# A change to a kernel

A Trainium2 kernel in raw Bass. Each change is traced through the code before it is run; then its result is given, and at the end why.

## The inputs

From the reference program:

~~~python
kernel_name = 'mk_xattn_ffn_d2_seqx_r4_e4c340'
~~~

The reference program's inputs, by name, type and shape:

~~~text
x: float32 [2, 512, 1024]
ctx_4096: float32 [2, 1024, 1024]
L0_xattn_x1_scale: float32 [1]
L0_xattn_x1_zp: float32 [1]
L0_xattn_x2_scale: float32 [1]
L0_xattn_x2_zp: float32 [1]
L0_ffn_gate_w: float32 [8, 1024]
L0_ffn_base_w: float32 [1024, 1024]
L0_ffn_base_b: float32 [1024]
L0_ffn_lora_A: float32 [8, 16, 1024]
L0_ffn_lora_B: float32 [8, 1024, 16]
L1_ffn_lora_A: float32 [8, 16, 1024]
L1_ffn_lora_B: float32 [8, 1024, 16]
L1_ffn_W: float32 [1024, 1024]
L1_ffn_bias: float32 [1024]
L1_ffn_lora_weights: float32 [8]
~~~

## The kernel

This version passes the check below. Parts that the changes do not touch are left out, as marked.

~~~python
from contextlib import ExitStack
import concourse.bass as bass
from concourse import mybir
F32 = mybir.dt.float32
F16 = mybir.dt.float16
BF16 = mybir.dt.bfloat16
I32 = mybir.dt.int32
ALU = mybir.AluOpType
ACT = mybir.ActivationFunctionType
AX = mybir.AxisListType
RMAX = bass.bass_isa.ReduceOp.max
P = 128
B = 2
S = 512
D = 1024
SK = 1024
TB = S // P
NT = B * TB
KT = D // P
HALF = 512
NBLK = KT * 2
# ... lines 22 to 24 left out
NAG = ER + E
EPS = 1e-5
ROUND = 12582912.0
# ... lines 28 to 34 stand in the diff
 K_BASE, K_GATE, K_LORA, K_SIG0, K_SIG1, K_NSIG0, K_NSIG1, K_PV0, K_PV1, K_BASE4, K_LORA4,
 K_END) = range(25)
class Chain:
    def __init__(self, engine, sem):
        self.engine, self.sem, self.n, self.loop = engine, sem, 0, None
    def add(self, instruction):
        instruction.then_inc(self.sem, 1)
        self.n += 1
    def then(self, instruction):
        self.add(instruction)
        self.engine.wait_ge(self.sem, self.value())
# ... lines 46 to 57 left out
def program(nc, x, ctx_n, ctx_t, prm, gate_t, base_t, base_b, a0_t, b0_t, w_t, bias4, a1_t, b1_t,
            coef, const, out):
    with ExitStack() as stack:
        def sb(name, shape, dt):
            return stack.enter_context(nc.sbuf_tensor(name, shape, dt))
        def sem(name):
            return stack.enter_context(nc.semaphore(name))
        xs = sb("xs", [P, NT * D], F32)
        slot = {n: sb(f"slot_{n}", [P, KT * D], F32) for n in "ABCD"}
        bias = sb("bias", [P, D], F32)
        ag = sb("ag", [P, 2, KT * NAG], F16)
        lb = sb("lb", [P, 2, D], F16)
        hT = sb("hT", [P, 2, 2, D], F16)
        hf = sb("hf", [P, D], F32)
        pf = sb("pf", [P, D], F32)
        ring = sb("ring", [P, 4, HALF], F32)
        lora_f = sb("lora_f", [P, KT * NAG + D], F32)
        identf = sb("identf", [P, P + E], F32)
        identb = sb("identb", [P, P], BF16)
        ones = sb("ones", [P, P], BF16)
        k_ = sb("k_", [P, K_END], F32)
        mx = sb("mx", [P, C_END], F32)
        mg = sb("mg", [P, C_END], F32)
        up = sb("up", [P, C_END], F32)
        down = sb("down", [P, C_END], F32)
        m8 = sb("m8", [P, KT], F32)
        m8b = sb("m8b", [P, KT], F32)
        bn = sb("bn", [P, 2, 6], F32)
# ... lines 86 to 92 stand in the diff
        ge = sb("ge", [P, 5, E], F32)
        sm = sb("sm", [P, 4], F32)
        scr = sb("scr", [P, 1], F32)
        scr2 = sb("scr2", [P, 1], F32)
        sc_pv = sb("sc_pv", [P, 1], F32)
        slot16 = {n: slot[n][:].bitcast(F16) for n in "ABCD"}
        slotb = slot["C"][:].bitcast(BF16)
        q2 = [slotb[:, b * KT * D:(b + 1) * KT * D] for b in range(B)]
# ... lines 101 to 103 left out
        q1n = [slot["D"][:, 0:D // 2].bitcast(BF16), lora_f[:, 2 * P:2 * P + D // 2].bitcast(BF16)]
# ... lines 105 to 107 left out
        ps = stack.enter_context(nc.psum_tensor("ps", [P, 8, HALF], F32))
        def banks(a, n=2):
            return ps[:, a:a + n, :].rearrange("p a b -> p (a b)")
        T_BANK, ACC_BANK, LOW_BANK, LOWT_BANK, LORA_BANK = 0, 2, 4, 5, 6
        PT_BANK, PV_BANK = 4, 6
        ld_const = sem("ld_const")
        ld_x = [sem(f"ld_x{i}") for i in range(NT)]
        ld_ctx = [[sem(f"ld_ctx{b}_{k}") for k in range(KT)] for b in range(B)]
        ld_base = [sem(f"ld_base{k}") for k in range(KT)]
# ... lines 117 to 121 left out
        q_stats = sem("q_stats")
        q_relu = sem("q_relu")
# ... lines 124 to 136 left out
        maxed = sem("maxed")
        allmax = sem("allmax")
        scaled = sem("scaled")
        cut_hi = sem("cut_hi")
        cut_lo = sem("cut_lo")
        stats = sem("stats")
# ... lines 143 to 169 left out
        CUT_BASE = CUT_LORA + NBLK
        CUT_T0 = CUT_BASE + NBLK
        CUT_N0 = CUT_T0 + NBLK
        CUT_N1 = CUT_N0 + NBLK
        CUT_T1 = CUT_N1 + NBLK
# ... lines 175 to 181 stand in the diff
            return lnp[:, bass.ds(t * 2 + j, 1)]
        def kc(c):
            return k_[:, c:c + 1]
        block = stack.enter_context(nc.Block())
        @block.sync
        def _(sp):
# ... lines 188 to 190 left out
            sp.dma_start(identf[:], const).then_inc(ld_const, 16)
            def load_x(t):
                sp.dma_start(xs[:, t * D:(t + 1) * D], rows(x, t)).then_inc(ld_x[t], 16)
# ... lines 194 to 208 stand in the diff
            sp.dma_start(lora_f[:, KT * P:KT * NAG].rearrange("p (k e) -> p k e", k=KT),
                         gate_t.rearrange("(k p) e -> p k e", p=P)).then_inc(ld_lora, 16)
            sp.dma_start(lora_f[:, KT * NAG:KT * NAG + D], b0_t).then_inc(ld_lora, 16)
            for k in range(KT):
                sp.dma_start(slot["A"][:, k * D:(k + 1) * D], rows(base_t, k)).then_inc(ld_base[k], 16)
            sp.dma_start(bias[:], base_b.partition_broadcast(P)).then_inc(ld_bias, 16)
            for t in range(TB, NT):
                load_x(t)
            sp.wait_ge(cut_hi, CUT_BASE)
            sp.wait_ge(cut_lo, CUT_BASE)
            for k in range(KT):
                load_ctx(1, k, "A")
            def stream_ctx_t(b, first):
                with sp.Fori(0, 4) as g:
                    for r in range(4):
                        sp.wait_ge(cut_lo, g * 4 + (first + r - 3))
                        sp.dma_start(ring[:, r, :],
                                     ctx_t[bass.ds(g * (2 * P) + (b * D + (r // 2) * P), P),
                                           (r % 2) * HALF:(r % 2 + 1) * HALF]).then_inc(ld_ring[r], 16)
# ... lines 228 to 230 left out
            sp.dma_start(bias[:], bias4.partition_broadcast(P)).then_inc(ld_bias, 16)
# ... lines 232 to 238 left out
            for k in range(KT):
                sp.dma_start(slot["C"][:, k * D:(k + 1) * D], rows(w_t, k)).then_inc(ld_w, 16)
# ... lines 241 to 245 left out
        def _(pool):
            def center(b, n):
                m = b * NBLK + n
                pool.wait_ge(q2_round, m + 1)
                nc.gpsimd.tensor_scalar(q2[b][:, n * HALF:(n + 1) * HALF], ring[:, n % 4, :],
                                        -(ROUND + 128.0), 1.0, ALU.add, ALU.mult).then_inc(q2_ready, 1)
            def add_column_term(b, j):
# ... lines 253 to 255 left out
                nc.gpsimd.tensor_tensor(xt(t), xt(t), cbias, ALU.add).then_inc(x_col, 1)
            def add_bias(t, s):
                pool.wait_ge(h_ready, s + 1)
                nc.gpsimd.tensor_tensor(xt(t), xt(t), bias[:], ALU.add).then_inc(x_biased, 1)
            def reduce(n, a, z):
                pool.wait_ge(maxed, n)
                nc.gpsimd.partition_all_reduce(mg[:, a:z], mx[:, a:z], P, RMAX).then_inc(allmax, 1)
            for n in range(NBLK):
# ... lines 264 to 270 stand in the diff
            add_bias(2, 2)
            for n in range(NBLK // 2):
                center(1, n)
            add_bias(3, 3)
            for n in range(NBLK // 2, NBLK):
# ... lines 276 to 285 stand in the diff
        @block.scalar
        def _(act):
# ... lines 288 to 299 stand in the diff
                if t >= 1:
# ... lines 301 to 306 stand in the diff
                nc.scalar.activation(xs[:, t * D:(t + 1) * D], xs[:, t * D:(t + 1) * D], ACT.Identity,
                                     bias=adj[:, j:j + 1]).then_inc(x_shifted, 1)
            def ctx_relu(b, n):
                m = b * NBLK + n
                act.wait_ge(ld_ctx[b][n // 2], 16)
                if n >= 4:
                    act.wait_ge(q2_ready, m - 3)
                elif b == 1 and n == 0:
                    act.wait_ge(x_col, TB)
                nc.scalar.activation(ring[:, n % 4, :], slot["BA"[b]][:, n * HALF:(n + 1) * HALF],
                                     ACT.Relu, scale=kc(K_R2), bias=kc(K_Z2)).then_inc(q2_relu, 1)
            def column_term(b):
                act.wait_ge(col_summed, b + 1)
                nc.scalar.activation(cbias, banks(T_BANK), ACT.Identity,
                                     scale=kc(K_GAMMA)).then_inc(col_ready, 1)
            def norm(t, need):
                act.wait_ge(stats, need)
                nc.scalar.activation(hf[:], xt(t), ACT.Identity, scale=param(t, 0),
                                     bias=param(t, 1)).then_inc(h_ready, 1)
            def turn_hi(s, side):
                for c in range(2):
                    act.wait_ge(h_turned, s * 2 + (1 + c))
                    nc.scalar.activation(hT[:, side, 0, c * HALF:(c + 1) * HALF],
                                         ps[:, T_BANK + c, :], ACT.Copy).then_inc(hT_hi, 1)
            def low_hi(n):
                act.wait_ge(lw_turned, n + 1)
                nc.scalar.activation(lwT[:, 0:P], ps[:, LOWT_BANK, 0:P], ACT.Copy,
                                     scale=LOWSCALE).then_inc(lwT_hi, 1)
            def gate(n):
                act.wait_ge(gate_gap, n + 1)
                nc.scalar.activation(gt[:, 4:5], gt[:, 3:4], ACT.Exp, scale=kc(K_GATE)).then_inc(gate_exp, 1)
            def cut(dst, src, col):
                nc.scalar.activation(dst, src, ACT.Copy, scale=up[:, col:col + 1]).then_inc(cut_hi, 1)
# ... lines 340 to 363 stand in the diff
            cut(ag[:, 0, :].rearrange("p (k c) -> p k c", k=KT)[:, :, ER:NAG],
                lora_f[:, KT * P:KT * NAG].rearrange("p (k c) -> p k c", k=KT), C_G)
            cut(lb[:, 0, :], lora_f[:, KT * NAG:KT * NAG + D], C_B)
            for half in range(2):
# ... lines 368 to 373 stand in the diff
                    turn_hi(t + 1, (t + 1) % 2)
                if t < TB - 2:
                    norm(t + 2, stats_of(t + 2))
                if t >= 2:
                    for n in range(4):
# ... lines 379 to 384 stand in the diff
                        ctx_relu(1, (t - 2) * 8 + n)
            column_term(1)
# ... lines 387 to 392 stand in the diff
                for i in range(2):
# ... lines 394 to 400 stand in the diff
                    low_hi(t)
            def attend(t, b, middle=None, last=None):
                s = t + NT
                act.wait_ge(max_ready, t + 1)
                nc.scalar.activation(pf[:], banks(ACC_BANK), ACT.Exp, scale=kc(K_SIG0 + b),
                                     bias=sm[:, 1:2], accum_out=sm[:, 2:3]).then_inc(p_ready, 1)
                turn_hi(s + 1, 0)
                norm((t + 2) % NT, t + (NT + 3))
                if middle:
                    middle(t)
                for c in range(2):
                    act.wait_ge(p_turned, t * 2 + (1 + c))
                    nc.scalar.activation(hT[:, 1, 0, c * HALF:(c + 1) * HALF], ps[:, PT_BANK + c, :],
                                         ACT.Copy, scale=TOP).then_inc(pT_hi, 1)
            def cut_n0(t):
                act.wait_ge(base_done, NT)
# ... lines 417 to 423 stand in the diff
            def cut_t1(t):
                for i in range(8):
                    act.wait_ge(ld_ring[i % 4], t * 32 + (16 * (4 + i // 4 + 1) - 64))
                    cut_block("A", (t - 2) * 8 + i, ring[:, i % 4, :], C_CTX1)
            def cut_w(t):
                for i in range(8):
# ... lines 430 to 436 stand in the diff
            attend(1, 0, cut_n1)
            act.wait_ge(cut_lo, CUT_N1)
            with act.Fori(2, TB) as t:
# ... lines 440 to 446 left out
            with act.Fori(0, NT // 2 - 1) as p:
                for i in range(2):
                    t = p * 2 + i
                    turn_hi(t + (2 * NT + 1), (i + 1) % 2)
                    norm(t + 2, t + (2 * NT + 3))
# ... lines 452 to 455 left out
        @block.vector
        def _(dve):
            ch = Chain(dve, dve_self)
# ... lines 459 to 489 stand in the diff
                V.tensor_scalar(pf[:], pf[:], 255.0, ROUND, ALU.min, ALU.add).then_inc(q_round, 1)
            def quant_turned(t):
                b, j = divmod(t, TB)
                bank = (LOW_BANK + j % 2) if b == 0 else LOW_BANK
                dve.wait_ge(q1_turned, t + 1)
                V.tensor_copy(q1T[b][:, j * D:(j + 1) * D],
                              ps[:, bank, :].bitcast(BF16)).then_inc(q1T_ready, 1)
            def ctx_round(b, n):
                dve.wait_ge(q2_relu, b * NBLK + n + 1)
                V.tensor_scalar(ring[:, n % 4, :], ring[:, n % 4, :], 255.0, ROUND, ALU.min,
                                ALU.add).then_inc(q2_round, 1)
            def quant_add(t):
                dve.wait_ge(q_acc, t + 1)
                dve.wait_ge(x_col, t + 1)
                bank = ACC_BANK if t % 2 == 0 else LORA_BANK
                V.scalar_tensor_tensor(out=xt(t), in0=banks(bank), scalar=kc(K_SS), in1=xt(t),
                                       op0=ALU.mult, op1=ALU.add).then_inc(x1_ready, 1)
                dve.wait_ge(x1_ready, t + 1)
# ... lines 508 to 521 stand in the diff
                                        None, ALU.bitwise_and))
                ch.then(V.tensor_scalar(mg[:, a:z], down[:, a:z], 2.0 ** -100, 2.0 ** 100,
                                        ALU.max, ALU.min))
                ch.then(V.reciprocal(mx[:, a:z], mg[:, a:z]))
                V.tensor_scalar(up[:, a:z], mx[:, a:z], TOP, None, ALU.mult)
                ch.then(V.tensor_scalar(down[:, a:z], mg[:, a:z], 1.0 / TOP, None, ALU.mult))
            def cut(dst_hi, dst_lo, src, c, n):
                dve.wait_ge(cut_hi, n + 1)
                V.scalar_tensor_tensor(out=dst_lo, in0=src, scalar=up[:, c:c + 1], in1=dst_hi,
                                       op0=ALU.mult, op1=ALU.subtract).then_inc(cut_lo, 1)
            def cut_block(to, blk, src, c, n):
                cut(slot16[to][:, bass.ds(blk * D, HALF)], slot16[to][:, bass.ds(blk * D + HALF, HALF)],
                    src, c, n)
            def turn_lo(s, side):
                for c in range(2):
                    dve.wait_ge(hT_hi, s * 2 + (1 + c))
                    ins = V.tensor_tensor(hT[:, side, 1, c * HALF:(c + 1) * HALF], ps[:, T_BANK + c, :],
                                          hT[:, side, 0, c * HALF:(c + 1) * HALF], ALU.subtract)
                ins.then_inc(hT_lo, 1)
            def low_lo(n):
                dve.wait_ge(lwT_hi, n + 1)
                V.scalar_tensor_tensor(out=lwT[:, P:2 * P], in0=ps[:, LOWT_BANK, 0:P], scalar=LOWSCALE,
                                       in1=lwT[:, 0:P], op0=ALU.mult, op1=ALU.subtract).then_inc(lwT_lo, 1)
            def gate(n):
                dve.wait_ge(low_done, n + 1)
                logit = ps[:, LOW_BANK, ER:NAG]
                ch.then(V.tensor_reduce(col(gt, 0), logit, AX.X, ALU.max))
                ch.then(V.scalar_tensor_tensor(out=ge[:, 0, :], in0=logit, scalar=col(gt, 0), in1=rev,
                                               op0=ALU.is_equal, op1=ALU.mult))
                ch.then(V.tensor_reduce(col(gt, 1), ge[:, 0, :], AX.X, ALU.max))
                ch.then(V.tensor_scalar(ge[:, 1, :], ge[:, 0, :], col(gt, 1), None, ALU.is_equal))
                ch.then(V.scalar_tensor_tensor(out=ge[:, 2, :], in0=ge[:, 1, :], scalar=-3e38, in1=logit,
                                               op0=ALU.mult, op1=ALU.add))
                ch.then(V.tensor_reduce(col(gt, 2), ge[:, 2, :], AX.X, ALU.max))
                V.tensor_tensor(col(gt, 3), col(gt, 2), col(gt, 0), ALU.subtract).then_inc(gate_gap, 1)
                ch.then(V.scalar_tensor_tensor(out=ge[:, 3, :], in0=ge[:, 2, :], scalar=col(gt, 2),
                                               in1=rev, op0=ALU.is_equal, op1=ALU.mult))
                ch.then(V.tensor_reduce(col(gt, 1), ge[:, 3, :], AX.X, ALU.max))
                ch.then(V.tensor_scalar(ge[:, 4, :], ge[:, 3, :], col(gt, 1), None, ALU.is_equal))
                dve.wait_ge(gate_exp, n + 1)
                ch.then(V.tensor_scalar(col(gt, 5), col(gt, 4), 1.0, None, ALU.add))
                ch.then(V.reciprocal(col(gt, 6), col(gt, 5)))
                ch.then(V.tensor_tensor(col(gt, 7), col(gt, 4), col(gt, 6), ALU.mult))
                ch.then(V.tensor_scalar(ge[:, 0, :], ge[:, 1, :], col(gt, 6), None, ALU.mult))
                ch.then(V.scalar_tensor_tensor(out=ge[:, 2, :], in0=ge[:, 4, :], scalar=col(gt, 7),
                                               in1=ge[:, 0, :], op0=ALU.mult, op1=ALU.add))
# ... lines 568 to 572 left out
            def linear_add(t, n, base_c, lora_c):
                dve.wait_ge(base_done, n + 1)
                dve.wait_ge(x_biased, n + 1)
                V.scalar_tensor_tensor(out=xt(t), in0=banks(ACC_BANK), scalar=kc(base_c), in1=xt(t),
                                       op0=ALU.mult, op1=ALU.add).then_inc(base_added, 1)
                dve.wait_ge(lora_done, n + 1)
                dve.wait_ge(base_added, n + 1)
                V.scalar_tensor_tensor(out=xt(t), in0=banks(LORA_BANK), scalar=kc(lora_c), in1=xt(t),
                                       op0=ALU.mult, op1=ALU.add).then_inc(lora_added, 1)
            V.memset(ones[:], 1.0)
            dve.wait_ge(ld_const, 32)
# ... lines 584 to 590 stand in the diff
            V.scalar_tensor_tensor(out=kc(K_GAMMA), in0=kc(K_D1), scalar=-1.0, in1=kc(K_SS),
                                   op0=ALU.mult, op1=ALU.mult)
            ch.then(V.scalar_tensor_tensor(out=kc(K_ALPHA), in0=kc(K_D2), scalar=-1.0, in1=kc(K_SS),
# ... lines 594 to 648 stand in the diff
                C_A, 0)
# ... lines 650 to 668 stand in the diff
                        ctx_round(1, (t - 2) * 8 + n)
                low_lo(t)
                quant_turned(TB + t)
# ... lines 672 to 691 stand in the diff
                                  (t - TB) * 4 + (CUT_BASE + r))
                    low_lo(t)
                    for c in range(2):
                        abs_max(m8[:, bass.ds((t - TB) * 2 + c, 1)],
# ... lines 696 to 703 stand in the diff
                dve.wait_ge(score_done, t + 1)
                ch.then(V.tensor_reduce(col(sm, 0), banks(ACC_BANK), AX.X, ALU.max))
                V.tensor_scalar(col(sm, 1), col(sm, 0), kc(K_NSIG0 + b), None,
                                ALU.mult).then_inc(max_ready, 1)
                turn_lo(s + 1, 0)
# ... lines 709 to 714 left out
                ch.then(V.reciprocal(col(sm, 3), col(sm, 2)))
                ch.then(V.tensor_scalar(col(sc_pv, 0), col(sm, 3), kc(pv_c), None, ALU.mult))
                for c in range(2):
                    dve.wait_ge(pT_hi, t * 2 + (1 + c))
                    ins = V.scalar_tensor_tensor(out=hT[:, 1, 1, c * HALF:(c + 1) * HALF],
                                                 in0=ps[:, PT_BANK + c, :], scalar=TOP,
                                                 in1=hT[:, 1, 0, c * HALF:(c + 1) * HALF],
                                                 op0=ALU.mult, op1=ALU.subtract)
                ins.then_inc(pT_lo, 1)
                if not first:
                    tile_stats(t - 1)
            ATTEND = 3 + STATS
            def attend_add(t):
                dve.wait_ge(pv_done, t + 1)
                V.scalar_tensor_tensor(out=xt(t), in0=banks(PV_BANK), scalar=col(sc_pv, 0), in1=xt(t),
                                       op0=ALU.mult, op1=ALU.add).then_inc(pv_added, 1)
            def cut_n0(t):
                for n in range(NBLK):
                    cut_block("D", n, slot["B"][:, n * HALF:(n + 1) * HALF], C_CTX0, CUT_T0 + n)
            def cut_n1(t):
                for n in range(NBLK):
                    cut_block("B", n, slot["A"][:, n * HALF:(n + 1) * HALF], C_CTX1, CUT_N0 + n)
            def cut_t1(t):
                for i in range(8):
                    cut_block("A", (t - 2) * 8 + i, ring[:, i % 4, :], C_CTX1,
                              (t - 2) * 8 + (CUT_N1 + i))
            def cut_w(t):
                for i in range(8):
                    n = (t - 5) * 8 + i
# ... lines 744 to 750 stand in the diff
                            ALU.mult).then_inc(scaled, 1)
            attend(1, 0, K_PV0, middle=cut_n1)
            with dve.Fori(2, TB) as t:
# ... lines 754 to 760 stand in the diff
            ch.then(V.tensor_scalar(lbf, lbf, scr[:], 2.0, ALU.mult, ALU.mult))
            abs_max(mx[:, C_A4:C_A4 + 1], lora_f[:, 0:KT * P])
            abs_max(mx[:, C_B4:C_B4 + 1], lbf)
            dve.wait_ge(ld_w, 16 * KT)
            for k in range(KT - 1):
                abs_max(m8[:, k:k + 1], slot["C"][:, k * D:(k + 1) * D])
# ... lines 767 to 773 stand in the diff
            cut(ag[:, 0, 0:KT * ER], ag[:, 1, 0:KT * ER], lora_f[:, 0:KT * P], C_A4, CUT_T1)
            cut(lb[:, 0, :], lb[:, 1, :], lbf, C_B4, CUT_T1 + 1)
            with dve.Fori(TB + 1, TB + 3) as t:
                ch.enter(t, TB + 1, ATTEND)
                attend(t, 1, K_PV1, middle=cut_w)
                ch.leave(2)
            attend(NT - 1, 1, K_PV1)
# ... lines 781 to 787 stand in the diff
                dve.wait_ge(low_done, n + 1)
                V.tensor_copy(lw, ps[:, LOW_BANK, 0:ER]).then_inc(lw_ready, 1)
                if turn is not None:
                    turn_lo(s + 1, turn)
# ... lines 792 to 800 left out
        def _(pe):
            MM = nc.tensor.matmul
            def turn_h(s):
                pe.wait_ge(h_ready, s + 1)
                for k in range(KT):
                    ins = nc.tensor.transpose(ps[:, T_BANK + k // 4, (k % 4) * P:(k % 4 + 1) * P],
                                              hf[:, k * P:(k + 1) * P], ident)
                    if k % 4 == 3:
                        ins.then_inc(h_turned, 1)
            def turn_q(t, bank):
                pe.wait_ge(q1_ready, t + 1)
                o = ps[:, bank, :].bitcast(BF16)
                for k in range(KT):
                    ins = nc.tensor.transpose(o[:, k * P:(k + 1) * P], q1n[t // TB][:, k * P:(k + 1) * P],
                                              identb[:])
                ins.then_inc(q1_turned, 1)
            def quant_product(t, waits):
# ... lines 818 to 820 left out
                for k in range(KT):
                    for half in range(2):
                        n = 2 * k + half
                        if waits:
                            pe.wait_ge(q2_ready, b * NBLK + n + 1)
                        ins = MM(ps[:, bank + half, :], q1T[b][:, j * D + k * P:j * D + (k + 1) * P],
                                 q2[b][:, n * HALF:(n + 1) * HALF], start=(k == 0), stop=(k == KT - 1))
                ins.then_inc(q_acc, 1)
            def column_sums(b):
                for half in range(2):
                    for k in range(KT):
                        n = 2 * k + half
                        ins = MM(ps[:, T_BANK + half, :], ones[:], q2[b][:, n * HALF:(n + 1) * HALF],
                                 start=(k == 0), stop=(k == KT - 1))
                ins.then_inc(col_summed, 1)
            PARTS = ((0, 0), (0, 1), (1, 0))
            def blocks(half, ks, side, w, first=None):
                for k in ks:
                    if first is not None:
                        pe.wait_ge(cut_lo, first + half * KT + k + 1)
                    for a, c in PARTS:
                        n = 2 * k + half
                        ins = MM(ps[:, ACC_BANK + half, :], hT[:, side, a, k * P:(k + 1) * P],
                                 slot16[w][:, n * D + c * HALF:n * D + (c + 1) * HALF],
                                 start=(k == 0 and (a, c) == (0, 0)), stop=(k == KT - 1 and a == 1))
                return ins
            def linear(n, s, side, width, turn=True, first=None, quant=None):
# ... lines 848 to 852 left out
                for k in range(KT):
                    for a, c in PARTS:
                        ins = MM(ps[:, LOW_BANK, 0:width], hT[:, side, a, k * P:(k + 1) * P],
                                 ag[:, c, k * width:(k + 1) * width],
                                 start=(k == 0 and (a, c) == (0, 0)), stop=(k == KT - 1 and a == 1))
                ins.then_inc(low_done, 1)
# ... lines 859 to 872 left out
                for half in range(2):
                    for a, c in PARTS:
                        ins = MM(ps[:, LORA_BANK + half, :], lwT[:, a * P:(a + 1) * P],
                                 lb[:, c, half * HALF:(half + 1) * HALF],
                                 start=((a, c) == (0, 0)), stop=(a == 1))
                ins.then_inc(lora_done, 1)
            pe.wait_ge(q_stats, 1)
# ... lines 880 to 915 left out
            def scores(t, keys):
                pe.wait_ge(hT_lo, t + (NT + 1))
                for k in range(KT):
                    for a, c in PARTS:
                        for half in range(2):
                            n = 2 * k + half
                            ins = MM(ps[:, ACC_BANK + half, :], hT[:, 0, a, k * P:(k + 1) * P],
                                     slot16[keys][:, n * D + c * HALF:n * D + (c + 1) * HALF],
                                     start=(k == 0 and (a, c) == (0, 0)), stop=(k == KT - 1 and a == 1))
                ins.then_inc(score_done, 1)
                turn_h(t + (NT + 1))
            def values(t, vals):
                pe.wait_ge(pT_lo, t + 1)
                for k in range(KT):
                    for a, c in PARTS:
                        for half in range(2):
                            n = 2 * k + half
                            ins = MM(ps[:, PV_BANK + half, :], hT[:, 1, a, k * P:(k + 1) * P],
                                     slot16[vals][:, n * D + c * HALF:n * D + (c + 1) * HALF],
                                     start=(k == 0 and (a, c) == (0, 0)), stop=(k == KT - 1 and a == 1))
                ins.then_inc(pv_done, 1)
            def turn_p(t):
                pe.wait_ge(p_ready, t + 1)
                for k in range(KT):
                    ins = nc.tensor.transpose(ps[:, PT_BANK + k // 4, (k % 4) * P:(k % 4 + 1) * P],
                                              pf[:, k * P:(k + 1) * P], ident)
                    if k % 4 == 3:
                        ins.then_inc(p_turned, 1)
# ... lines 944 to 1013 left out
~~~

## The check

Each version is built for the chip and then run in the instruction-level simulator with its race detector on. The run must end, and the outputs must be finite and agree with the reference within bounds. A version can fail by a data race, a semaphore race, a deadlock, NaN or inf, wrong values, a read of memory that it has not written, or a refusal by the build. The simulator fills memory that was never written with NaN and refuses most reads of bytes that still belong to an earlier tile.

## Change 1, to the kernel above

~~~diff
--- before.py
+++ after.py
@@ -28,7 +28,7 @@
 HSCALE = 1024.0
 TOP = 16384.0
 LOWSCALE = 2.0 ** -20
-MAGIC = float(0x5F3759DF)
+MAGIC = float(0x5F3759DF - 0x400000)
 EXPONENT = 0x7F800000
 C_BASE, C_A, C_G, C_B, C_CTX0, C_CTX1, C_W, C_A4, C_B4, C_END = range(10)
 (K_S1, K_Z1, K_S2, K_Z2, K_R1, K_R2, K_D1, K_D2, K_SS, K_ALPHA, K_BETA, K_GAMMA, K_TMP,
@@ -86,7 +86,10 @@
         mv = sb("mv", [P, 2], F32)
         nt = sb("nt", [P, 4], F32)
         lnp = sb("lnp", [P, 2 * NT], F32)
-        lnq = sb("lnq", [P, 2 * TB], F32)
+        lnq = sb("lnq", [P, 2, TB], F32)
+        bnq = sb("bnq", [P, TB, 2, 6], F32)
+        mvq = sb("mvq", [P, TB, 2], F32)
+        ntq = sb("ntq", [P, 3, TB], F32)
         rsq = sb("rsq", [P, TB], F32)
         adj = sb("adj", [P, TB], F32)
         gt = sb("gt", [P, 8], F32)
@@ -175,7 +178,7 @@
         CUT_LORA4 = CUT_T1 + 2
         CUT_W = CUT_LORA4 + NBLK
         def stats_of(s):
-            return s + 1 if s < TB else s + 1 + TB
+            return s + 1 if s < TB else s + TB
         def xt(t, c=0, n=D):
             return xs[:, bass.ds(t * D + c, n)]
         def param(t, j):
@@ -194,15 +197,9 @@
             def load_ctx(b, k, to):
                 sp.dma_start(slot[to][:, k * D:(k + 1) * D],
                              ctx_n[b * SK + k * P:b * SK + (k + 1) * P, :]).then_inc(ld_ctx[b][k], 16)
-            load_x(0)
-            load_x(1)
-            load_ctx(0, 0, "B")
-            load_ctx(0, 1, "B")
-            load_x(2)
-            load_ctx(0, 2, "B")
-            load_ctx(0, 3, "B")
-            load_x(3)
-            for k in range(4, KT):
+            for t in range(TB):
+                load_x(t)
+            for k in range(KT):
                 load_ctx(0, k, "B")
             sp.dma_start(lora_f[:, 0:KT * P].rearrange("p (k e) -> p k e", k=KT),
                          a0_t.rearrange("(k p) e -> p k e", p=P)).then_inc(ld_lora, 16)
@@ -264,7 +261,7 @@
                 center(0, n)
             for j in range(TB):
                 add_column_term(0, j)
-            reduce(1, C_BASE, C_CTX0 + 1)
+            reduce(1, C_BASE, C_B + 1)
             pool.wait_ge(ld_bias, 16)
             for t in range(2):
                 add_bias(t, t)
@@ -276,10 +273,11 @@
                 center(1, n)
             for j in range(TB):
                 add_column_term(1, j)
+            reduce(2, C_CTX0, C_CTX0 + 1)
             with pool.Fori(TB, NT) as t:
                 add_bias(t, t)
-            reduce(2, C_CTX1, C_CTX1 + 1)
-            reduce(3, C_W, C_END)
+            reduce(3, C_CTX1, C_CTX1 + 1)
+            reduce(4, C_W, C_END)
             pool.wait_ge(ld_bias, 32)
             with pool.Fori(0, NT) as t:
                 add_bias(t, t + 2 * NT)
@@ -288,12 +286,12 @@
             own = Chain(act, act_self)
             def quant_relu(t):
                 j = t % TB
-                act.wait_ge(q_stats, t + 1)
+                act.wait_ge(q_stats, t // TB + 1)
                 if t >= 1:
                     act.wait_ge(q1_ready, t)
                 nc.scalar.activation(pf[:], xs[:, t * D:(t + 1) * D], ACT.Relu,
-                                     scale=lnq[:, 2 * j:2 * j + 1],
-                                     bias=lnq[:, 2 * j + 1:2 * j + 2]).then_inc(q_relu, 1)
+                                     scale=lnq[:, 0, j:j + 1],
+                                     bias=lnq[:, 1, j:j + 1]).then_inc(q_relu, 1)
             def quant_center(t):
                 j = t % TB
                 act.wait_ge(q_round, t + 1)
@@ -301,6 +299,8 @@
                     act.wait_ge(q1_turned, t)
                 nc.scalar.activation(q1n[t // TB], pf[:], ACT.Copy, bias=-(ROUND + 128.0),
                                      accum_out=rsq[:, j:j + 1]).then_inc(q1_ready, 1)
+            def quant_shift(t):
+                j = t % TB
                 act.wait_ge(q1_ready, t + 1)
                 own.then(nc.scalar.activation(adj[:, j:j + 1], rsq[:, j:j + 1], ACT.Identity,
                                               scale=kc(K_ALPHA), bias=kc(K_BETA)))
@@ -340,24 +340,18 @@
             def cut_block(to, n, src, col):
                 cut(slot16[to][:, bass.ds(n * D, HALF)], src, col)
             act.wait_ge(ld_const, 32)
-            quant_relu(0)
-            quant_center(0)
-            quant_relu(1)
-            quant_center(1)
-            for n in range(4):
+            for j in range(TB):
+                quant_relu(j)
+                ctx_relu(0, 2 * j)
+                ctx_relu(0, 2 * j + 1)
+                quant_center(j)
+            for n in range(2 * TB, NBLK):
                 ctx_relu(0, n)
-            quant_relu(2)
-            quant_center(2)
-            for n in range(4, 8):
-                ctx_relu(0, n)
-            quant_relu(3)
-            quant_center(3)
-            for n in range(8, NBLK):
-                ctx_relu(0, n)
+            for j in range(TB):
+                quant_shift(j)
             column_term(0)
             norm(0, stats_of(0))
             turn_hi(0, 0)
-            norm(1, stats_of(1))
             act.wait_ge(scaled, 1)
             cut(ag[:, 0, :].rearrange("p (k c) -> p k c", k=KT)[:, :, 0:ER],
                 lora_f[:, 0:KT * P].rearrange("p (k c) -> p k c", k=KT), C_A)
@@ -368,6 +362,7 @@
                 for k in range(KT):
                     n = 2 * k + half
                     cut_block("D", n, slot["A"][:, n * HALF:(n + 1) * HALF], C_BASE)
+            norm(1, stats_of(1))
             for t in range(TB):
                 gate(t)
                 if t < TB - 1:
@@ -379,6 +374,7 @@
                         ctx_relu(1, (t - 2) * 8 + n)
                 quant_relu(TB + t)
                 quant_center(TB + t)
+                quant_shift(TB + t)
                 low_hi(t)
                 if t >= 2:
                     for n in range(4, 8):
@@ -387,6 +383,7 @@
             norm(TB, stats_of(TB))
             turn_hi(TB, 0)
             norm(TB + 1, stats_of(TB + 1))
+            act.wait_ge(scaled, 2)
             act.wait_ge(q_acc, NT)
             act.wait_ge(col_summed, 2)
             with act.Fori(TB // 2, NT // 2) as p:
@@ -394,7 +391,7 @@
                     t = p * 2 + i
                     gate(t)
                     turn_hi(t + 1, (i + 1) % 2)
-                    norm((t + 2) % NT, t + (3 + TB))
+                    norm((t + 2) % NT, t + (2 + TB))
                     for r in range(4):
                         act.wait_ge(ld_ring[r], (t - (TB - 1)) * 16)
                         cut_block("C", (t - TB) * 4 + r, ring[:, r, :], C_CTX0)
@@ -417,7 +414,7 @@
                 for n in range(NBLK):
                     cut_block("D", n, slot["B"][:, n * HALF:(n + 1) * HALF], C_CTX0)
             def cut_n1(t):
-                act.wait_ge(scaled, 2)
+                act.wait_ge(scaled, 3)
                 act.wait_ge(cut_lo, CUT_N0)
                 for n in range(NBLK):
                     cut_block("B", n, slot["A"][:, n * HALF:(n + 1) * HALF], C_CTX1)
@@ -430,7 +427,7 @@
                     n = (t - 5) * 8 + i
                     cut_block("D", n, slot["C"][:, bass.ds(n * HALF, HALF)], C_W)
             def cut_lora4(t):
-                act.wait_ge(scaled, 3)
+                act.wait_ge(scaled, 4)
                 cut(ag[:, 0, 0:KT * ER], lora_f[:, 0:KT * P], C_A4)
                 cut(lb[:, 0, :], lora_f[:, KT * NAG:KT * NAG + D], C_B4)
             attend(0, 0, cut_n0)
@@ -459,31 +456,42 @@
             V = nc.vector
             def col(t_, a):
                 return t_[:, a:a + 1]
+            def newton(hv, t, y):
+                ch.then(V.tensor_scalar(t.bitcast(I32), hv.bitcast(I32), 1, None,
+                                        ALU.logical_shift_right))
+                ch.then(V.tensor_scalar(y.bitcast(I32), t.bitcast(I32), -1.0, MAGIC, ALU.mult, ALU.add))
+                for _ in range(3):
+                    if t.shape[1] == 1:
+                        ch.then(V.scalar_tensor_tensor(out=t, in0=y, scalar=hv, in1=y, op0=ALU.mult,
+                                                       op1=ALU.mult))
+                    else:
+                        ch.then(V.tensor_tensor(t, y, y, ALU.mult))
+                        ch.then(V.tensor_tensor(t, t, hv, ALU.mult))
+                    ch.then(V.scalar_tensor_tensor(out=y, in0=t, scalar=1.5, in1=y, op0=ALU.subtract,
+                                                   op1=ALU.mult))
             def rstd(src_lo, src_hi):
                 V.bn_stats(bn[:, 0, :], src_lo)
                 ch.then(V.bn_stats(bn[:, 1, :], src_hi))
                 V.memset(nt[:, 3:4], 0.0)
                 ch.then(V.bn_aggr(mv[:], bn[:]))
-                ch.then(V.tensor_scalar(col(nt, 0), mv[:, 1:2], EPS, None, ALU.add))
-                ch.then(V.tensor_scalar(col(nt, 1).bitcast(I32), col(nt, 0).bitcast(I32), 1, None,
-                                        ALU.logical_shift_right))
-                ch.then(V.tensor_scalar(col(nt, 2).bitcast(I32), col(nt, 1).bitcast(I32), -1.0, MAGIC,
-                                        ALU.mult, ALU.add))
-                for _ in range(3):
-                    ch.then(V.tensor_tensor(col(nt, 1), col(nt, 2), col(nt, 2), ALU.mult))
-                    ch.then(V.scalar_tensor_tensor(out=col(nt, 1), in0=col(nt, 1), scalar=-0.5,
-                                                   in1=col(nt, 0), op0=ALU.mult, op1=ALU.mult))
-                    ch.then(V.scalar_tensor_tensor(out=col(nt, 2), in0=col(nt, 1), scalar=1.5,
-                                                   in1=col(nt, 2), op0=ALU.add, op1=ALU.mult))
-            RSTD = 5 + 9
-            def quant_stats(t):
-                j = t % TB
-                dve.wait_ge(ld_x[t], 16)
-                rstd(xs[:, t * D:t * D + HALF], xs[:, t * D + HALF:(t + 1) * D])
-                ch.then(V.tensor_scalar(lnq[:, 2 * j:2 * j + 1], col(nt, 2), kc(K_R1), None, ALU.mult))
-                ch.then(V.tensor_scalar(col(nt, 1), mv[:, 0:1], lnq[:, 2 * j:2 * j + 1], -1.0,
-                                        ALU.mult, ALU.mult))
-                V.tensor_scalar(lnq[:, 2 * j + 1:2 * j + 2], col(nt, 1), kc(K_Z1), None,
+                ch.then(V.tensor_scalar(col(nt, 0), mv[:, 1:2], EPS, 0.5, ALU.add, ALU.mult))
+                newton(col(nt, 0), col(nt, 1), col(nt, 2))
+            RSTD = 3 + 8
+            def quant_stats(b):
+                for j in range(TB):
+                    t = b * TB + j
+                    dve.wait_ge(ld_x[t], 16)
+                    V.bn_stats(bnq[:, j, 0, :], xs[:, t * D:t * D + HALF])
+                    ins = V.bn_stats(bnq[:, j, 1, :], xs[:, t * D + HALF:(t + 1) * D])
+                ch.then(ins)
+                for j in range(TB):
+                    ins = V.bn_aggr(mvq[:, j, :], bnq[:, j, :, :])
+                ch.then(ins)
+                ch.then(V.tensor_scalar(ntq[:, 0, :], mvq[:, :, 1], EPS, 0.5, ALU.add, ALU.mult))
+                newton(ntq[:, 0, :], ntq[:, 1, :], ntq[:, 2, :])
+                ch.then(V.tensor_scalar(lnq[:, 0, :], ntq[:, 2, :], kc(K_R1), -1.0, ALU.mult, ALU.mult))
+                ch.then(V.tensor_tensor(ntq[:, 1, :], mvq[:, :, 0], lnq[:, 0, :], ALU.mult))
+                V.tensor_scalar(lnq[:, 1, :], ntq[:, 1, :], -1.0, kc(K_Z1), ALU.mult,
                                 ALU.add).then_inc(q_stats, 1)
             def quant_round(t):
                 dve.wait_ge(q_relu, t + 1)
@@ -508,14 +516,12 @@
             def tile_stats(t):
                 V.memset(scr2[:], 0.0)
                 rstd(xt(t, 0, HALF), xt(t, HALF, HALF))
-                ch.then(V.tensor_scalar(param(t, 0), col(nt, 2), HSCALE, None, ALU.mult))
-                V.scalar_tensor_tensor(out=param(t, 1), in0=mv[:, 0:1], scalar=-1.0, in1=param(t, 0),
-                                       op0=ALU.mult, op1=ALU.mult).then_inc(stats, 1)
-            STATS = RSTD + 1
+                V.tensor_scalar(param(t, 0), col(nt, 2), -HSCALE, None, ALU.mult)
+                V.tensor_scalar(param(t, 1), mv[:, 0:1], col(nt, 2), HSCALE, ALU.mult,
+                                ALU.mult).then_inc(stats, 1)
+            STATS = RSTD
             def abs_max(dst, src):
                 V.tensor_reduce(dst, src, AX.X, ALU.max, apply_absolute_value=True)
-            def max_of(c, tmp=m8):
-                V.tensor_reduce(mx[:, c:c + 1], tmp[:], AX.X, ALU.max)
             def scales(n, a, z):
                 dve.wait_ge(allmax, n)
                 ch.then(V.tensor_scalar(down[:, a:z].bitcast(I32), mg[:, a:z].bitcast(I32), EXPONENT,
@@ -584,7 +590,6 @@
             V.tensor_copy(identb[:], ident)
             ch.then(V.reciprocal(k_[:, K_R1:K_R1 + 1], kc(K_S1)))
             ch.then(V.reciprocal(k_[:, K_R2:K_R2 + 1], kc(K_S2)))
-            quant_stats(0)
             V.tensor_scalar(kc(K_D1), kc(K_Z1), 128.0, None, ALU.subtract)
             V.tensor_scalar(kc(K_D2), kc(K_Z2), 128.0, None, ALU.subtract)
             ch.then(V.tensor_tensor(kc(K_SS), kc(K_S1), kc(K_S2), ALU.mult))
@@ -594,55 +599,41 @@
                                            op0=ALU.mult, op1=ALU.mult))
             ch.then(V.scalar_tensor_tensor(out=kc(K_BETA), in0=kc(K_ALPHA), scalar=-float(D),
                                            in1=kc(K_D1), op0=ALU.mult, op1=ALU.mult))
-            quant_round(0)
-            quant_stats(1)
-            quant_turned(0)
-            quant_round(1)
-            for n in range(4):
+            quant_stats(0)
+            for j in range(TB):
+                quant_round(j)
+                ctx_round(0, 2 * j)
+                ctx_round(0, 2 * j + 1)
+                if j >= 1:
+                    quant_turned(j - 1)
+            ctx_round(0, 2 * TB)
+            ctx_round(0, 2 * TB + 1)
+            quant_turned(TB - 1)
+            for n in range(2 * TB + 2, NBLK):
                 ctx_round(0, n)
-            quant_turned(1)
-            quant_stats(2)
-            quant_round(2)
-            for n in range(4, 8):
-                ctx_round(0, n)
-            quant_turned(2)
-            quant_stats(3)
-            quant_round(3)
-            for n in range(8, NBLK):
-                ctx_round(0, n)
-            quant_turned(3)
-            for k in range(KT):
-                abs_max(m8b[:, k:k + 1], slot["B"][:, k * D:(k + 1) * D])
             dve.wait_ge(ld_lora, 48)
             abs_max(mx[:, C_A:C_A + 1], lora_f[:, 0:KT * P])
             abs_max(mx[:, C_G:C_G + 1], lora_f[:, KT * P:KT * NAG])
             ch.then(V.tensor_reduce(mx[:, C_B:C_B + 1], lora_f[:, KT * NAG:KT * NAG + D], AX.X, ALU.max,
                                     apply_absolute_value=True))
-            max_of(C_CTX0, m8b)
-            quant_add(0)
-            tile_stats(0)
-            quant_add(1)
-            tile_stats(1)
-            for k in range(KT):
-                if k == KT // 2:
-                    quant_add(2)
+            for k in range(KT - 1):
                 dve.wait_ge(ld_base[k], 16)
-                if k < KT - 1:
-                    abs_max(m8[:, k:k + 1], slot["A"][:, k * D:(k + 1) * D])
+                abs_max(m8[:, k:k + 1], slot["A"][:, k * D:(k + 1) * D])
+                if k == 2:
+                    quant_add(0)
+                if k == 4:
+                    quant_add(1)
+            dve.wait_ge(ld_base[KT - 1], 16)
             ch.then(V.tensor_reduce(m8[:, KT - 1:KT], slot["A"][:, (KT - 1) * D:KT * D], AX.X, ALU.max,
                                     apply_absolute_value=True))
             V.tensor_reduce(mx[:, C_BASE:C_BASE + 1], m8[:], AX.X, ALU.max).then_inc(maxed, 1)
-            turn_lo(0, 0)
-            quant_add(3)
-            scales(1, C_BASE, C_CTX0 + 1)
+            tile_stats(0)
+            quant_add(2)
+            scales(1, C_BASE, C_B + 1)
             V.tensor_scalar(kc(K_BASE), down[:, C_BASE:C_BASE + 1], 1.0 / HSCALE, None, ALU.mult)
             V.tensor_scalar(kc(K_GATE), down[:, C_G:C_G + 1], 1.0 / HSCALE, None, ALU.mult)
             V.tensor_scalar(kc(K_LORA), down[:, C_A:C_A + 1], down[:, C_B:C_B + 1],
-                            2.0 / (HSCALE * LOWSCALE), ALU.mult, ALU.mult)
-            V.tensor_scalar(kc(K_SIG0), down[:, C_CTX0:C_CTX0 + 1], 1.0 / HSCALE, None, ALU.mult)
-            V.tensor_scalar(kc(K_NSIG0), down[:, C_CTX0:C_CTX0 + 1], -1.0 / HSCALE, None, ALU.mult)
-            V.tensor_scalar(kc(K_PV0), down[:, C_CTX0:C_CTX0 + 1], 1.0 / TOP, None,
-                            ALU.mult).then_inc(scaled, 1)
+                            2.0 / (HSCALE * LOWSCALE), ALU.mult, ALU.mult).then_inc(scaled, 1)
             hi3 = ag[:, 0, :].rearrange("p (k c) -> p k c", k=KT)
             lo3 = ag[:, 1, :].rearrange("p (k c) -> p k c", k=KT)
             cut(hi3[:, :, 0:ER], lo3[:, :, 0:ER], lora_f[:, 0:KT * P].rearrange("p (k c) -> p k c", k=KT),
@@ -650,19 +641,29 @@
             cut(hi3[:, :, ER:NAG], lo3[:, :, ER:NAG],
                 lora_f[:, KT * P:KT * NAG].rearrange("p (k c) -> p k c", k=KT), C_G, 1)
             cut(lb[:, 0, :], lb[:, 1, :], lora_f[:, KT * NAG:KT * NAG + D], C_B, 2)
+            turn_lo(0, 0)
             for i in range(NBLK):
                 half, k = divmod(i, KT)
                 n = 2 * k + half
                 cut_block("D", n, slot["A"][:, n * HALF:(n + 1) * HALF], C_BASE, CUT_LORA + i)
-            tile_stats(2)
-            tile_stats(3)
+                if i == 3:
+                    quant_add(3)
+                if i == KT - 1:
+                    tile_stats(1)
             dve.wait_ge(scaled, 1)
             for t in range(TB):
                 dve.wait_ge(cut_lo, CUT_LORA)
                 gate(t)
+                if t == 0:
+                    tile_stats(2)
+                    quant_stats(1)
+                elif t == 1:
+                    tile_stats(3)
+                    tile_stats(0)
+                else:
+                    tile_stats(t - 1)
                 if t < TB - 1:
                     turn_lo(t + 1, (t + 1) % 2)
-                quant_stats(TB + t)
                 quant_round(TB + t)
                 if t >= 2:
                     for n in range(4):
@@ -672,20 +673,28 @@
                 if t >= 2:
                     for n in range(4, 8):
                         ctx_round(1, (t - 2) * 8 + n)
+                for k in range(2 * t, 2 * t + 2):
+                    abs_max(m8b[:, k:k + 1], slot["B"][:, k * D:(k + 1) * D])
                 linear_add(t, t, K_BASE, K_LORA)
                 dve.wait_ge(lora_added, t + 1)
-                tile_stats(t)
+            V.tensor_reduce(mx[:, C_CTX0:C_CTX0 + 1], m8b[:], AX.X, ALU.max).then_inc(maxed, 1)
             quant_add(TB)
             tile_stats(TB)
             turn_lo(TB, 0)
             for t in range(TB + 1, NT):
                 quant_add(t)
                 tile_stats(t)
+            scales(2, C_CTX0, C_CTX0 + 1)
+            V.tensor_scalar(kc(K_SIG0), down[:, C_CTX0:C_CTX0 + 1], 1.0 / HSCALE, None, ALU.mult)
+            V.tensor_scalar(kc(K_NSIG0), down[:, C_CTX0:C_CTX0 + 1], -1.0 / HSCALE, None, ALU.mult)
+            V.tensor_scalar(kc(K_PV0), down[:, C_CTX0:C_CTX0 + 1], 1.0 / TOP, None,
+                            ALU.mult).then_inc(scaled, 1)
             with dve.Fori(TB // 2, NT // 2) as p:
                 ch.enter(p, TB // 2, 2 * (GATE + STATS))
                 for i in range(2):
                     t = p * 2 + i
                     gate(t)
+                    tile_stats(t - 1)
                     turn_lo(t + 1, (i + 1) % 2)
                     for r in range(4):
                         cut_block("C", (t - TB) * 4 + r, ring[:, r, :], C_CTX0,
@@ -696,8 +705,8 @@
                                 slot["A"][:, bass.ds((t - TB) * (2 * D) + c * D, D)])
                     linear_add(t, t, K_BASE, K_LORA)
                     dve.wait_ge(lora_added, t + 1)
-                    tile_stats(t)
                 ch.leave(NT // 2 - TB // 2)
+            tile_stats(NT - 1)
             V.tensor_reduce(mx[:, C_CTX1:C_CTX1 + 1], m8[:], AX.X, ALU.max).then_inc(maxed, 1)
             def attend(t, b, pv_c, first=False, middle=None, late=None):
                 s = t + NT
@@ -744,7 +753,7 @@
                     cut_block("D", n, slot["C"][:, bass.ds(n * HALF, HALF)], C_W,
                               (t - 5) * 8 + (CUT_LORA4 + i))
             attend(0, 0, K_PV0, first=True, middle=cut_n0)
-            scales(2, C_CTX1, C_CTX1 + 1)
+            scales(3, C_CTX1, C_CTX1 + 1)
             V.tensor_scalar(kc(K_SIG1), down[:, C_CTX1:C_CTX1 + 1], 1.0 / HSCALE, None, ALU.mult)
             V.tensor_scalar(kc(K_NSIG1), down[:, C_CTX1:C_CTX1 + 1], -1.0 / HSCALE, None, ALU.mult)
             V.tensor_scalar(kc(K_PV1), down[:, C_CTX1:C_CTX1 + 1], 1.0 / TOP, None,
@@ -754,7 +763,7 @@
                 ch.enter(t, 2, ATTEND)
                 attend(t, 0, K_PV0, middle=cut_t1)
                 ch.leave(TB - 2)
-            dve.wait_ge(scaled, 2)
+            dve.wait_ge(scaled, 3)
             attend(TB, 1, K_PV1)
             dve.wait_ge(ld_lora, 96)
             lbf = lora_f[:, KT * NAG:KT * NAG + D]
@@ -767,7 +776,7 @@
             ch.then(V.tensor_reduce(m8[:, KT - 1:KT], slot["C"][:, (KT - 1) * D:KT * D], AX.X, ALU.max,
                                     apply_absolute_value=True))
             V.tensor_reduce(mx[:, C_W:C_W + 1], m8[:], AX.X, ALU.max).then_inc(maxed, 1)
-            scales(3, C_W, C_END)
+            scales(4, C_W, C_END)
             V.tensor_scalar(kc(K_BASE4), down[:, C_W:C_W + 1], 1.0 / HSCALE, None, ALU.mult)
             V.tensor_scalar(kc(K_LORA4), down[:, C_A4:C_A4 + 1], down[:, C_B4:C_B4 + 1],
                             1.0 / (HSCALE * LOWSCALE), ALU.mult, ALU.mult).then_inc(scaled, 1)
@@ -781,7 +790,7 @@
             attend_add(NT - 1)
             dve.wait_ge(pv_added, NT)
             tile_stats(NT - 1)
-            dve.wait_ge(scaled, 3)
+            dve.wait_ge(scaled, 4)
             dve.wait_ge(cut_lo, CUT_LORA4)
             def linear(t, s, turn):
                 n = t + NT
~~~

### Trace

1. Inventory in diff order.
 - `MAGIC` drops by 0x400000.
 - `lnq` becomes [P,2,TB]; `bnq`, `mvq`, `ntq` are added (192+32+48 bytes).
 - `stats_of` for s >= TB loses one.
 - SP loads x tiles 0..3 first, then ctx 0..7.
 - Pool: `reduce(1)` covers C_BASE..C_B; new `reduce(2)` covers C_CTX0; later ones become 3 and 4.
 - ACT: `q_stats` counts batches; shift leaves `quant_center`; quant and ctx work interleave; `norm(1)` moves behind the cuts; waits on `scaled` become 2, 3, 4; the Fori norm needs `t+(2+TB)`.
 - DVE: `newton`, shorter `rstd`, batched `quant_stats`, `RSTD = 3 + 8`, `STATS = RSTD`; quant_adds, tile_stats, `turn_lo(0,0)` and slot B maxima move; `scales` is renumbered.

2. Is the sign and seed algebra right? With h = (var+eps)/2, the bits of h are those of x less 0x800000, half of that is 0x400000, so the lowered `MAGIC` gives the old seed. Each trip computes y = (h·y² - 1.5)·y, which flips the sign. Three flips give -rstd. `param(t,0)` = y·(-HSCALE) = +rstd·HSCALE; `param(t,1)` = mean·y·HSCALE = -mean·rstd·HSCALE. `lnq[:,0]` = y·R1·(-1), positive; `lnq[:,1]` = -mean·lnq0 + Z1. These match the removed formulas.

3. Chain counts in the loops: `rstd` has bn_stats, bn_aggr, tensor_scalar (3), then 2 + 3·2 = 8 for width 1, total 11 = `RSTD`. `tile_stats` adds no `ch.then`, so `STATS` = 11. `attend` has its max reduction and two more, 3 + STATS. The wide branch (3 per trip) runs only outside Fori and is counted in Python. The constants hold.

4. Same-engine reads: in `quant_stats` eight bn_stats run and the last is chained; four bn_aggr, last chained. VectorE is strict FIFO by the Trainium skill's PSUM page, and a wait on the last instruction's completion covers the earlier ones. `ntq` rows are written before use, each step chained. `mvq[:, :, 1]` is a [P,4] view of stride 2; operands are SBUF fp32, scalars are [P,1] or immediates. `param(t,0)` is unincremented, but `param(t,1)` follows it and carries `stats`.

5. `stats` by hand. DVE order: tile 0 (1), tile 1 at i == 7 (2), tile 2 at t=0 (3), tiles 3 and 0 at t=1 (4, 5), tile 1 at t=2 (6), tile 2 at t=3 (7), tiles 4..7 (8..11). `stats_of(4)` = 8 and `stats_of(5)` = 9 agree. Fori t=4..7 adds tiles 3,4,5,6 (12..15), then `tile_stats(NT - 1)` gives 16.
 ACT needs: t=4 norm(6,10), t=5 norm(7,11), t=6 norm(0,12), t=7 norm(1,13); tile 0 was refreshed at 5, tile 1 at 6. attend(0) takes norm(2,11), attend(1) norm(3,12), attend(2) norm(4,13), attend(5) norm(7,16). Tile 3's refresh is exactly 12, tile 4's 13, tile 7's 16. attend(6) needs 17, made by `tile_stats(0)` in attend(1). No stale statistics.

6. Do the delayed `tile_stats(t - 1)` read finished x? Each trip ends in `dve.wait_ge(lora_added, t + 1)`, so the next trip's read is ordered. Overwriting `param` follows the old norm through PE's product and `base_done`.

7. Interleave at the start. ACT trip 0: `quant_relu(0)` at q_stats 1, ctx_relu 0,1, then `quant_center(0)` at q_round 1. DVE trip 0: quant_round(0), ctx_round 0,1. Trip 1: ACT `quant_center(1)` needs q1_turned 1; DVE quant_turned(0) comes after ctx_round 3. Trip 2: ctx_relu 4 needs q2_ready 1, from Pool center 0. Trip 3: ctx_relu 7 needs q2_ready 4. After it DVE does ctx_round 8,9, then quant_turned(3), before 10..15. Could PE sit in a product waiting on q2_ready 16 ahead of turn_q(3)? The old ACT order forced turn_q(0..2) ahead of blocks 8..15, but turn_q(3)'s place is in the omitted PE lines. This stays open.

8. `quant_shift` alters xs after q_stats 1 covered all eight bn_stats and after the relu on the same engine; it waits `q1_ready`. K_ALPHA and K_BETA precede q_stats 1. `lnq` is rewritten by quant_stats(1) only after `quant_round(3)` waited q_relu 4. quant_stats(1) needs ld_x[4..7], which SP issues before its wait on CUT_BASE. ACT at t=0 waits q_stats 2, and DVE reaches it after gate(0) with no wait on later ACT work.

9. `quant_add(3)` now comes after scaled 1 and three base cuts. ACC_BANK: quant_add(2) still precedes `scales(1`, so base blocks waiting on cut_lo are safe. LORA_BANK: the LoRA product reads lwT, whose low half `low_lo(0)` writes after gate(0), later on DVE than quant_add(3). Slot D: q1n[0] is overwritten by ACT cuts after scaled 1, which follows quant_turned(3) and so q1_turned 4. Where q1T[0] lies is omitted; if it lay in slot D, safety would rest on `turn_hi(0, 0)` waiting on h_turned with PE's product(3) issued before turn_h(0), since matmuls complete in order. That PE order is omitted too.

10. `turn_lo(0,0)` after the three LoRA cuts needs ACT's earlier turn_hi(0). ACT's norm(1) needs stats 2, made at i = 7; DVE's cuts wait only on `cut_hi`, which ACT raises without waiting. hf is free, as turn_hi(0) took both h_turned. No cycle.

11. Slot B maxima: two columns per trip, k = 0..7 over t = 0..3. The data was ordered by ctx_round's `q2_relu` wait, and B is rewritten only in cut_n1. The m8b reduction follows waits on base_added 4. maxed 2, allmax 2, scaled 2: Pool reaches reduce(2) after add_column_term(1,3), which needs column_term(1), issued by ACT before its scaled 2 wait. K_SIG0 for ACT closes at that wait. DVE reads K_NSIG0 with no scaled 2 wait, yet gate's chained waits in between cover the earlier write. scales(3) pairs with scaled 3, scales(4) with 4.

12. Space: 272 bytes are added; E is omitted, so the total cannot be formed, and growth is small.

13. Weighing: no fault follows from printed lines. The riskiest access is the ACT cut into slot D while quant_add(3) is pending; q1n[0] is closed by `quant_turned(TB - 1)` ahead of `scales(1`, and q1T[0] is the remaining doubt beside PE's place for turn_q(3). A pass is expected.

Verdict before the run: it passes the check (chance of passing: 77 in 100).

### Result

The version passed the check.

## Why change 1 passed

A near version deadlocked:

~~~text
DeadlockException: Deadlock detected!
simulate(): machine quiescent with 38 timeline(s) still parked — deadlock:
  core 0 I-1492: parked on SemWait { wait: SyncWait { sync_type: semaphore, id: 159, ant_name: Some("cut_hi"), wait_mode: sem_ge_imm, wait_value: Some(1), wait_reg: None }, receive_overhead_ns: 7 }
  core 0 I-276: parked on SemWait { wait: SyncWait { sync_type: semaphore, id: 162, ant_name: Some("h_ready"), wait_mode: sem_ge_imm, wait_value: Some(2), wait_reg: None }, receive_overhead_ns: 35 }
[cut]
~~~

From that version to this one:

~~~diff
--- before.py
+++ after.py
@@ -353,5 +353,4 @@
             norm(0, stats_of(0))
             turn_hi(0, 0)
-            norm(1, stats_of(1))
             act.wait_ge(scaled, 1)
             cut(ag[:, 0, :].rearrange("p (k c) -> p k c", k=KT)[:, :, 0:ER],
@@ -364,4 +363,5 @@
                     n = 2 * k + half
                     cut_block("D", n, slot["A"][:, n * HALF:(n + 1) * HALF], C_BASE)
+            norm(1, stats_of(1))
             for t in range(TB):
                 gate(t)
@@ -523,6 +523,4 @@
             def abs_max(dst, src):
                 V.tensor_reduce(dst, src, AX.X, ALU.max, apply_absolute_value=True)
-            def max_of(c, tmp=m8):
-                V.tensor_reduce(mx[:, c:c + 1], tmp[:], AX.X, ALU.max)
             def scales(n, a, z):
                 dve.wait_ge(allmax, n)
~~~

The easiest place to break is the order of ACT's `norm(1, stats_of(1))` against its cuts. `stats_of(1)` is 2. DVE raises `stats` to 1 in `tile_stats(0)` and to 2 only in `tile_stats(1)`, under `if i == KT - 1:`, after the LoRA cuts and eight base cuts. Each of those DVE cuts first runs `dve.wait_ge(cut_hi, n + 1)`, and `cut_hi` comes from ACT's own cuts.

The passing version puts `norm(1, stats_of(1))` after ACT's LoRA and base cuts. Once `scaled` is 1, these cuts contain no further wait, so ACT can raise all the counts that DVE needs before it waits for `stats` 2.

The near version had the norm before `act.wait_ge(scaled, 1)`. ACT then waited for `stats` 2 before any cut, while DVE waited for `cut_hi` 1 in its first cut. The message shows exactly that value for `cut_hi`, and `h_ready` stuck below 2, the increment that this norm would give. The `h_ready` waiter is likely Pool's `add_bias(1, 1)`. ACT's parked wait is in the cut part of the message. The rule, that each engine issues in program order and a wait blocks what follows, rests on the code and the message. The removed `max_of` helper is inert. Execution on a chip: not run.

The trace in hindsight. The forecast was right. Step 10 decided it: it places `stats` 2 at i = 7 and notes that ACT raises `cut_hi` without waiting, which is the cycle the near version closed. Step 13 ranks slot D as the riskiest place instead, although the near run points to the order in step 10.

Step 9 is false in "three base cuts": `if i == 3` follows `cut_block` for i = 0, 1, 2 and 3, so four DVE base cuts come before `quant_add(3)`. Its conclusion stands.

Steps 7 and 9 left open PE's place for `turn_q(3)` and the location of q1T[0], both on left-out lines. The pass shows no deadlock or detected race from them in the simulator; it does not show where those lines stand.

To carry over. When a statistics producer on one engine is moved behind operations that wait for a second engine, check that the second engine's consumer of those statistics comes after the increments those operations need.
